# A change to a kernel

A Trainium2 kernel in raw Bass. Each change is traced through the code before it is run; then its result is given, and at the end why.

## The inputs

The reference program's inputs, by name, type and shape:

~~~text
x: float32 [100000, 16]
src: int32 [50000]
dst: int32 [50000]
edge_attr_2: float32 [50000, 2]
edge_attr_8: float32 [50000, 8]
edge_weight: float32 [50000]
node_vec1: float32 [100000, 1]
L0_gnn_weight: float32 [16]
L0_gnn_self_loop_weight: float32 []
L1_gnn_weight: float32 [4, 4, 16, 16]
L2_gnn_ln_g_n: float32 [16]
L2_gnn_ln_b_n: float32 [16]
L2_gnn_We_n: float32 [8, 128]
L2_gnn_be_n: float32 [128]
L2_gnn_Wr_n: float32 [16, 8]
L2_gnn_b_n: float32 [8]
L2_gnn_ln_g_r: float32 [16]
L2_gnn_ln_b_r: float32 [16]
L2_gnn_We_r: float32 [8, 128]
L2_gnn_be_r: float32 [128]
L2_gnn_Wr_r: float32 [16, 8]
L2_gnn_b_r: float32 [8]
L3_gnn_W_msg_tp: float32 [16, 8, 16]
L3_gnn_W_msg_lin: float32 [16, 16]
L3_gnn_W_upd_tp: float32 [16, 16, 16]
L3_gnn_W_upd_lin: float32 [16, 16]
~~~

## The kernel

This version passes the check below. Parts that the changes do not touch are left out, as marked.

~~~python
import concourse.bass as bass
from concourse import mybir
from contextlib import ExitStack
P = 128
N, E, D = 100000, 50000, 16
COLS = 784
NPAD = P * COLS
BC = 16
NB = COLS // BC
BW = BC * D
ROWS = 3
JB = 17
NBS = ROWS * JB
JW = JB * 28
CH = 112
NCH = COLS // CH
CW = CH * D
PER = CH // BC
FULL = N // COLS
LAST = N - FULL * COLS
WIDE = FULL // 16 * 16
ET = E // P
REST = E - ET * P
EC = 392
VS, GS = 14, 28
NAT = ET + 1
T = 440
G = 8
GROUPS = T // G
RING = 4
FD, FS = 21, 13
D_EW, D_SRC, D_LO, D_HI, D_REV, D_FWD = 0, 1, 2, 3, 4, 12
S_FWD, S_UV, S_DST, S_LO, S_HI = 0, 8, 10, 11, 12
T2 = 8
A9 = T2 + 1
HALF = 8
ZW = T
EPS = 1e-5
class Steps:
    def __init__(self, eng, sem):
        self.eng, self.sem, self.k = eng, sem, 0
    def did(self, instruction):
        self.k += 1
        instruction.then_inc(self.sem, 1)
    def settle(self):
        self.eng.wait_ge(self.sem, self.k)
def build_gnn(nc, x_in, src_in, dst_in, attr2_in, attr8_in, attr8_rev_in, ew_in, w0_in, slw_in, w1_in,
              g_n_in, b_n_in, We_n_in, be_n_in, Wr_n_in, bias_n_in,
# ... lines 49 to 51 left out
    ALU, ACT, AX = mybir.AluOpType, mybir.ActivationFunctionType, mybir.AxisListType
    NORM_MSG = float((D * T2) ** -0.5)
    NORM_UPD = float((D * D) ** -0.5)
    NORM_LIN = float(D ** -0.5)
    ctx = ExitStack()
    with ctx:
        def sb(name, shape, dt=f32):
            return ctx.enter_context(nc.sbuf_tensor(name, shape, dt))
        def sem(name):
            return ctx.enter_context(nc.semaphore(name))
        table = nc.dram_tensor("table", (NPAD, D), f32)
        rec_by = [nc.dram_tensor("edges_by_dst", (P * T, FD), f32),
                  nc.dram_tensor("edges_by_src", (P * T, FS), f32)]
        scan = [nc.dram_tensor(f"scan{s}", (P, T * BW), f32) for s in range(2)]
        scan_by_column = nc.dram_tensor("scan_by_column", (P, T * BW), f32)
# ... lines 67 to 77 left out
        pos = [sb(f"pos{s}", [P, EC], i32) for s in range(2)]
        rows = [sb(f"rows{k}", [P, G * D]) for k in range(RING)]
        rec = [sb(f"rec{k}", [P, G * FD]) for k in range(RING)]
        keep = [sb(f"keep{s}", [P, T]) for s in range(2)]
        last = [sb(f"last{s}", [P, NBS], i32) for s in range(2)]
# ... lines 83 to 101 left out
        def stage(words, dt=f32):
            nonlocal at
            at += words
            ap = x[:, at - words:at]
            return ap.bitcast(dt) if dt != f32 else ap
        ids = [stage(EC, i32), stage(EC, i32)]
        ew_s = stage(EC)
        a2_s, a8_s, r8_s = stage(EC * 2), stage(EC * T2), stage(EC * T2)
        ki = [stage(EC, i32) for _ in range(6)]
        OH = h[:, 0:NBS * EC // 2].bitcast(bf16).rearrange("p (j u) -> p j u", j=NBS)
        JG = NBS * GS
# ... lines 113 to 130 left out
        def late(words):
            nonlocal nat_at
            nat_at += words
            return natD[:, nat_at - words:nat_at]
        W1 = late(2048)
        W2 = [late(576), late(576)]
# ... lines 137 to 147 left out
        assert nat_at <= NAT * FD, nat_at
        sq2 = work[:, 7168:7168 + CW]
        small2 = natS[:, 4096:4096 + 4 * CH]
        outer, outerT = prod[:, 1024:1536], prod[:, 1536:2048]
        wide = [natS[:, i * 1024:(i + 1) * 1024] for i in range(4)]
        sums_in = [work[:, i * 2048:(i + 1) * 2048] for i in range(2)]
        siluT, tC = work[:, 4096:4096 + CW], work[:, 4096 + CW:4096 + 2 * CW]
        tD = natD[:, 2048:2048 + CW]
        halves = [prod[:, i * 512:(i + 1) * 512] for i in range(4)]
        in_natS = [natS[:, i * 2048:(i + 1) * 2048] for i in range(2)]
        accs = [[prod, work[:, 6144:8192]], in_natS, in_natS, [work[:, 7168:9216], in_natS[1]]]
        psK = ctx.enter_context(nc.psum_tensor("psK", [P, 2048], f32))
        psX = ctx.enter_context(nc.psum_tensor("psX", [P, 2048], f32))
        psT = psX[:, 0:512]
        psP = [psX[:, 512:1024], psX[:, 1024:1536]]
        psR = psX[:, 1536:2048]
        product_at = psP + [psK[:, 0:512], psK[:, 512:1024]]
        raw = [psR[:, 256 + i * P:256 + (i + 1) * P] for i in range(2)]
        psQ = [psX[:, 0:1024], psX[:, 1024:2048]]
        pre = [ps[:, :].rearrange("p (b c) -> p b c", c=512)[:, 0:ROWS, 0:JW] for ps in (psX, psK)]
        mixb = psK[:, 0:CW]
        means = [psX[:, i * CH:(i + 1) * CH] for i in range(2)]
        sdevs = [psX[:, 512 + i * 512:512 + i * 512 + CH] for i in range(2)]
        masks = sem("masks")
        cleared = sem("cleared")
        ids_in = sem("ids_in")
        attrs_in = sem("attrs_in")
        small_in = sem("small_in")
        weights = sem("weights")
        x_in_sem = sem("x_in")
        unstaged = sem("unstaged")
        copied = sem("copied")
        zeroed = [sem(f"zeroed{s}") for s in range(2)]
        in_block = sem("in_block")
        counted = sem("counted")
        places = [sem(f"places{s}") for s in range(2)]
        firstT = sem("firstT")
        hits = sem("hits")
        kept = sem("kept")
        placed = [sem(f"placed{s}") for s in range(2)]
        expanded = sem("expanded")
        late_in = sem("late_in")
        w4_psum = sem("w4_psum")
        w4_ready = sem("w4_ready")
        stored = sem("stored")
        dve_step = sem("dve_step")
        names = ("taken", "outer", "bandT", "bandS", "prod", "used", "preact", "silu", "hats", "hatsraw",
                 "abs", "lo", "spread", "summed", "run")
        lacks = [("outer", "bandT", "bandS", "prod", "used", "preact", "silu", "hats", "hatsraw"),
                 ("taken", "preact", "silu"),
                 ("taken", "outer", "preact", "silu", "hats", "hatsraw"),
                 ("taken", "outer", "hats", "hatsraw")]
        ed = [{n: sem(f"e{l}_{n}") for n in names if n not in lacks[l]} for l in range(4)]
        gath = [sem(f"gath{k}") for k in range(RING)]
        rec_in = [sem(f"rec{k}") for k in range(RING)]
        run_out = [sem(f"out{p}") for p in range(2)]
        nnames = ("load0", "load1", "scaled", "mixed", "relu", "took", "center", "square", "varsum", "sdev", "norm",
                  "floor", "center2", "square2", "varsum2", "store")
        lacks = [("load0", "load1", "scaled", "mixed", "relu", "took", "floor", "center2", "square2", "varsum2"),
                 ("floor", "center2", "square2", "varsum2"), ("scaled", "mixed", "varsum"),
                 ("scaled", "mixed", "relu", "floor", "center2", "square2", "varsum2")]
        nd = [{n: sem(f"n{l}_{n}") for n in nnames if n not in lacks[l]} for l in range(4)]
        unames = ("load0", "load1", "filled", "emptied", "prod", "used", "half", "preact", "silu", "resid", "done")
        up = {n: sem(f"u_{n}") for n in unames}
        root_s = {n: sem(f"r_{n}") for n in ("rows", "rowsS", "sums", "added")}
        def v3(ap, f=D):
            return ap.rearrange("p (u f) -> p u f", f=f)
        def node_rows(t):
            return t.ap().rearrange("(p c) f -> p (c f)", p=P)
        def slots(s):
            return rec_by[s].ap().rearrange("(p t) f -> p (t f)", p=P)
        def at_chunk(t, c):
            return t[:, c * CW:(c + 1) * CW]
        FIELDS = [FD, FS]
        ORDER = [0, 1, 0, 1]
        LO, HI, ROW = [D_LO, S_LO], [D_HI, S_HI], [D_SRC, S_DST]
        def field(l, k, f, n=1):
            F = FIELDS[ORDER[l]]
            return v3(rec[k][:, 0:G * F], F)[:, :, f:f + n]
        def turns(g, n):
            return g // n + 1
        def past(l, k, n):
            return l * ((GROUPS - k + n - 1) // n)
        def fetched(l, g):
            return 16 * (past(l, g % RING, RING) + turns(g, RING))
        def gathered(l, g):
            return 16 * G * (past(l, g % RING, RING) + turns(g, RING))
        def kept_runs(l, g):
            return 16 * (past(l, g % 2, 2) + turns(g, 2))
        MASKS = 12
        CLEARED = 12
        IDS = 16 * 4
        ATTRS = 16 * 8
        SMALL = 16 * 2
        WEIGHTS = 16 * (2 + 8 * 13)
        LATE = 16 * 9
        NATIVE = 16 * NAT
        def last_run(c):
            return max(GROUPS - 2, (T - 1 - (NB - PER * (c + 1))) // G)
        TWOS = COLS // 8 - GROUPS
        def root_block(g):
            return (2 * g, 2) if g < TWOS else (g + TWOS, 1)
        QUADS = CH // 4
        DEEP = 4
        LAG = DEEP - 1
        PARTS = [(0, 4), (4, 3), (7, 4), (11, 3)]
        def bank_S(c, j):
            return 8 * c + j
        def bank_U(c, j):
            return 8 * c + 4 + j
        def products(q):
            return (wide[q % DEEP].rearrange("p (u k i) -> p u k i", k=D, i=D),
                    halves[q % DEEP].rearrange("p (u k i) -> p u k i", k=D, i=D // 2))
        block = ctx.enter_context(nc.Block())
        @block.sync
        def _(sp):
            def load(o, i, signal):
                sp.dma_start(o, i).then_inc(signal, 16)
            sp.wait_ge(cleared, CLEARED)
            with nc.allow_non_contiguous_dma(reason="the last column of edges and small weights"):
                for t, a in zip(ids, (dst_in, src_in)):
                    load(t[:, 0:ET], a[0:ET * P].rearrange("(p c) -> p c", p=P), ids_in)
                    load(t[0:REST, ET:ET + 1], a[ET * P:E].rearrange("(p c) -> p c", c=1), ids_in)
                load(ew_s[:, 0:ET], ew_in[0:ET * P].rearrange("(p c) -> p c", p=P), attrs_in)
                load(ew_s[0:REST, ET:ET + 1], ew_in[ET * P:E].rearrange("(p c) -> p c", c=1), attrs_in)
                for t, a, f in ((r8_s, attr8_rev_in, T2), (a8_s, attr8_in, T2), (a2_s, attr2_in, 2)):
                    load(t[:, 0:ET * f], a[0:ET * P, :].rearrange("(p c) f -> p (c f)", p=P), attrs_in)
                    load(t[0:REST, ET * f:(ET + 1) * f], a[ET * P:E, :], attrs_in)
                def empty(s):
                    sp.dma_start(slots(s).rearrange("p (k w) -> p k w", w=ZW),
                                 zeros[:, None, :].to_broadcast([P, FIELDS[s] * T // ZW, ZW]))\
                        .then_inc(zeroed[s], 16)
                empty(0)
                load(w0[:, :], w0_in[None, :].to_broadcast([P, D]), small_in)
                load(slw1[:, :], slw_in[None, :].to_broadcast([P, 1]), small_in)
                sp.wait_ge(unstaged, 1)
                sp.wait_ge(copied, 6)
                for a, b in ((0, WIDE), (WIDE, FULL)):
                    load(x[a:b, :], x_in[a * COLS:b * COLS, :].rearrange("(p c) f -> p (c f)", c=COLS), x_in_sem)
                load(x[FULL:FULL + 1, 0:LAST * D], x_in[FULL * COLS:N, :].rearrange("(p c) f -> p (c f)", p=1),
# ... lines 288 to 305 left out
                for l in range(4):
                    s, e = ORDER[l], ed[l]
                    F = FIELDS[s]
                    def fetch(g):
                        sp.dma_start(rec[g % RING][:, 0:G * F], slots(s)[:, g * (G * F):(g + 1) * (G * F)])\
                            .then_inc(rec_in[g % RING], 16)
                    def keep_run(g):
                        sp.wait_ge(e["run"], G * g + G)
                        to = scan_by_column if l == 3 else scan[l % 2]
                        sp.dma_start(to.ap()[:, g * (G * BW):(g + 1) * (G * BW)], accs[l][g % 2])\
                            .then_inc(run_out[g % 2], 16)
                    if l < 2:
                        sp.wait_ge(placed[l], NATIVE)
                    for g in range(RING):
                        fetch(g)
                    if l == 0:
                        for v in range(8):
                            load(mlinT[0:D, D * v:D * v + D], Wmlin_in.rearrange("q h -> h q"), late_in)
                        load(v3(upd[0:D, :]), Wupd_in.rearrange("i h k -> h i k"), late_in)
                    for g in range(GROUPS - RING):
                        sp.wait_ge(e["spread"], g + 1)
                        sp.wait_ge(e["lo"], g + 1)
                        fetch(g + RING)
                        if g:
                            keep_run(g - 1)
                    def runs_out(g):
                        for q in (g - 1, g):
                            sp.wait_ge(run_out[q % 2], kept_runs(l, q))
                    def block_sums(c):
# ... lines 335 to 343 left out
                        for j in range(0, PER):
                            t = sp.value_load(last[s][0:1, bass.ds(j + c * PER, 1)], min_val=0, max_val=T - 1)
                            sp.dma_start(to[:, bass.ds(j * BW, BW)], whole.ap()[:, bass.ds(t * BW, BW)])\
                                .then_inc(signal, 16)
                    for g in range(GROUPS - RING - 1, GROUPS - 1):
                        keep_run(g)
                    sp.wait_ge(e["summed"], GROUPS * G)
                    for c in range(NCH):
                        if c == 1:
                            keep_run(GROUPS - 1)
                        if l == 0 and c % 2:
                            continue
                        runs_out(last_run(c))
                        block_sums(c)
        @block.gpsimd
        def _(pool):
            pool.memset(ident[:, :], 0.0).then_inc(masks, 1)
            pool.memset(lower[:, :], 1.0).then_inc(masks, 1)
            pool.memset(rowmask[:, :], 1.0).then_inc(masks, 1)
            pool.memset(padmask[:, :], 1.0).then_inc(masks, 1)
            pool.memset(allones[:, :], 1.0).then_inc(masks, 1)
            pool.iota(iota1[:, :], pattern=[[1, P]], base=1, channel_multiplier=0,
                      allow_small_or_imprecise_dtypes=True).then_inc(masks, 1)
            pool.iota(iotaT, pattern=[[1, T]], base=0, channel_multiplier=0,
                      allow_small_or_imprecise_dtypes=True).then_inc(masks, 1)
            pool.wait_ge(masks, 4)
            pool.affine_select(out=ident[:, :], in_=ident[:, :], compare_op=ALU.not_equal, fill=1.0, base=0,
                               pattern=[[-1, P]], channel_multiplier=1).then_inc(masks, 1)
            pool.affine_select(out=lower[:, :], in_=lower[:, :], compare_op=ALU.is_gt, fill=0.0, base=0,
                               pattern=[[1, P]], channel_multiplier=-1).then_inc(masks, 1)
            pool.affine_select(out=padmask[:, :], in_=padmask[:, :], compare_op=ALU.is_gt, fill=0.0, base=REST,
                               pattern=[[-P, 2]], channel_multiplier=-1).then_inc(masks, 1)
            pool.affine_select(out=rowmask[:, :], in_=rowmask[:, :], compare_op=ALU.is_ge, fill=0.0, base=0,
                               pattern=[[-D, 8]], channel_multiplier=1).then_inc(masks, 1)
            pool.wait_ge(masks, MASKS - 1)
            pool.affine_select(out=rowmask[:, :], in_=rowmask[:, :], compare_op=ALU.is_ge, fill=0.0, base=D - 1,
                               pattern=[[D, 8]], channel_multiplier=-1).then_inc(masks, 1)
            def place(s):
                F, nat = FIELDS[s], (natD, natS)[s]
                pool.wait_ge(zeroed[s], 16)
                pool.wait_ge(copied, 6)
                for v in range(VS):
                    pool.wait_ge(places[s], v + 1)
                    for u in range(v * GS, min(v * GS + GS, NAT)):
                        n = REST if u == ET else P
                        pool.indirect_dma_start(
                            out=rec_by[s].ap(), out_offset=bass.IndirectOffsetOnAxis(ap=pos[s][0:n, u:u + 1], axis=0),
                            in_=nat[0:n, u * F:(u + 1) * F], in_offset=None).then_inc(placed[s], 16)
            place(0)
            for l in range(4):
                e = ed[l]
                used = e[("taken", "outer", "bandT", "bandT")[l]]
                F, f = FIELDS[ORDER[l]], ROW[ORDER[l]]
                pool.wait_ge(nd[l]["store"], 16 * NCH)
                for g in range(GROUPS):
                    k = g % RING
                    pool.wait_ge(rec_in[k], fetched(l, g))
                    if g >= RING:
                        pool.wait_ge(used, g - RING + 1)
                    for u in range(G):
                        pool.indirect_dma_start(
                            out=rows[k][:, u * D:(u + 1) * D], out_offset=None, in_=table.ap(),
                            in_offset=bass.IndirectOffsetOnAxis(
                                ap=rec[k][:, u * F + f:u * F + f + 1].bitcast(i32), axis=0))\
                            .then_inc(gath[k], 16)
                if l == 0:
                    place(1)
            def finish(c):
                xs = x[:, bass.ds(c * CW, CW)]
                pool.wait_ge(up["emptied"], bank_U(c, 3) + 1)
                pool.wait_ge(up["resid"], c + 1)
                nc.gpsimd.tensor_tensor(xs, xs, tC, ALU.add).then_inc(up["done"], 1)
            def update(c, first):
                xs = x[:, bass.ds(c * CW, CW)]
                for q in range(QUADS):
                    if q == 17 and not first:
                        finish(c - 1)
                    if q == 21:
                        nc.gpsimd.tensor_tensor(xs, xs, h[:, bass.ds(c * CW, CW)], ALU.add).then_inc(up["resid"], 1)
                    w, hf = products(q)
                    pool.wait_ge(up["used"], c * QUADS + (q + 1))
                    nc.gpsimd.tensor_tensor(hf, w[:, :, :, 0:8], w[:, :, :, 8:16], ALU.add).then_inc(up["half"], 1)
            update(0, True)
            for c in range(1, NCH):
                update(c, False)
        @block.tensor
        def _(pe):
            pe.wait_ge(masks, MASKS)
            def count(s):
                if s:
                    pe.wait_ge(kept, 1)
                for w, ps in ((allones, psX), (lower, psK)):
                    for b in range(ROWS):
                        if w is allones:
                            pe.wait_ge(in_block, ROWS * s + (b + 1))
                        for v in range(VS):
                            k = nc.tensor.matmul(v3(ps[:, b * 512:b * 512 + JW], GS), w[:, :],
                                                 OH[:, b * JB:(b + 1) * JB, v * GS:(v + 1) * GS],
                                                 start=v == 0, stop=v == VS - 1)
                    k.then_inc(counted, 1)
                pe.wait_ge(places[s], VS)
                nc.tensor.transpose(psK[:, 0:P], first128, ident[:, :]).then_inc(firstT, 1)
                pe.wait_ge(hits, s + 1)
                nc.tensor.matmul(psK[:, 512:512 + T], onesf, hitT, start=True, stop=True).then_inc(firstT, 1)
            count(0)
            count(1)
            pe.wait_ge(kept, 2)
            for l in range(4):
                e = ed[l]
                if l == 1:
                    pe.wait_ge(expanded, 1)
                if l == 2:
                    parts = [(s, 64 * q, 64, W2[s][:, q * 288:(q + 1) * 288]) for s in range(2) for q in range(2)]
                elif l == 3:
                    parts = [(0, 64 * m, 64, W3[:, m * 512:(m + 1) * 512]) for m in range(2)]
                else:
                    parts = []
                n = len(parts)
# ... lines 462 to 474 left out
                def sums(q, half):
                    if half == 0:
                        pe.wait_ge(e["spread"], q + 1)
                        pe.wait_ge(e["lo"], q + 1)
                    if q:
                        pe.wait_ge(e["run"], q * G + (4 * half + 4 - G))
                    sums_of(q, range(4 * half, 4 * half + 4))
                def late_product(g, m):
                    s, row, high, w = parts[m]
                    if g == 1:
                        pe.wait_ge(e["used"], m + 1)
                    elif g > 1:
                        pe.wait_ge(e["run"], (g - 2) * G + 2 * (m - 1))
                    nc.tensor.matmul(psK[:, (m - 2) * 512:(m - 2) * 512 + w.shape[1]],
                                     featT[row:row + high, s * P:(s + 1) * P], w[row:row + high, :],
                                     start=True, stop=True).then_inc(e["prod"], 1)
                def upper_sums(g):
                    pe.wait_ge(e["spread"], g)
                    pe.wait_ge(e["lo"], g)
                    if g > 1:
                        pe.wait_ge(e["run"], (g - 1) * G)
                    sums_of(g - 1, range(4, 8))
                def lower_sums(g):
                    for b in range(2):
                        pe.wait_ge(e["used"], g * n + 3 + b)
                        sums_of(g - 1, (2 * b, 2 * b + 1))
                def product(g, m):
                    s, row, high, w = parts[m]
                    if g:
                        pe.wait_ge(e["used"], (g - 1) * n + (m + 1))
                    nc.tensor.matmul(psP[m % 2][:, 0:w.shape[1]], featT[row:row + high, s * P:(s + 1) * P],
                                     w[row:row + high, :],
                                     start=True, stop=True).then_inc(e["prod"], 1)
                def root_rows(g):
                    pe.wait_ge(root_s["rows"], g + 1)
                    for b in range(root_block(g)[1]):
                        nc.tensor.transpose(psT[:, 256 + b * P:256 + (b + 1) * P], rootH[:, b * P:(b + 1) * P],
                                            ident[:, :])
                def root_products(g):
                    pe.wait_ge(root_s["rowsS"], g + 1)
                    if g:
                        pe.wait_ge(root_s["added"], g)
                    for b in range(root_block(g)[1]):
                        for s in range(2):
                            kk = nc.tensor.matmul(psR[:, b * P:(b + 1) * P],
                                                  rootT[:, (2 * s + b) * P:(2 * s + b + 1) * P],
                                                  Wroot[s], start=s == 0, stop=s == 1)
                    kk.then_inc(root_s["sums"], 1)
                def outer_products(g):
                    pe.wait_ge(e["outer"], g + 1)
                    for m in range(4):
                        a = nc.tensor.transpose(psT[:, m * P:(m + 1) * P], outer[:, m * P:(m + 1) * P], ident[:, :])
                    a.then_inc(e["bandT"], 1)
                    pe.wait_ge(e["bandS"], g + 1)
                    if g:
                        pe.wait_ge(e["used"], g)
                    for m in range(4):
                        a = nc.tensor.matmul(psP[0][:, m * P:(m + 1) * P], outerT[:, m * P:(m + 1) * P], W1[:, 0:P],
                                             start=True, stop=True)
                    a.then_inc(e["prod"], 1)
                for g in range(GROUPS):
                    k = g % RING
                    if l == 1:
                        outer_products(g)
                    elif l:
                        pe.wait_ge(gath[k], gathered(l, g))
                        if l == 2:
                            root_rows(g)
                        nc.tensor.transpose(psT[:, (k % 2) * P:(k % 2 + 1) * P], rows[k][:, :], ident[:, :])\
                            .then_inc(e["bandT"], 1)
                        pe.wait_ge(e["bandS"], g + 1)
                        for m in range(2):
                            product(g, m)
                    if l == 2:
                        for m in range(2, 4):
                            late_product(g, m)
                        root_products(g)
                        if g:
                            upper_sums(g)
                            lower_sums(g)
                    elif g:
                        for half in range(2):
                            sums(g - 1, half)
                sums(GROUPS - 1, 0)
                sums(GROUPS - 1, 1)
                if l == 1:
                    pe.wait_ge(late_in, LATE)
                    nc.tensor.matmul(psR[:, 0:256], mlinT[0:D, :], upd[0:D, :], start=True, stop=True)\
                        .then_inc(w4_psum, 1)
                    pe.wait_ge(w4_ready, 1)
            def next_bank(n):
                if n >= 4:
                    pe.wait_ge(up["emptied"], n - 3)
                return (n % 4) * 512
            def silu_rows(c, j):
                pe.wait_ge(up["silu"], 2 * c + (1 + j // 2))
                o = next_bank(bank_S(c, j))
                b0, nb = PARTS[j]
                for b in range(nb):
                    k = nc.tensor.transpose(psK[:, o + b * P:o + (b + 1) * P], tC[:, (b0 + b) * P:(b0 + b + 1) * P],
                                            ident[:, :])
                k.then_inc(up["filled"], 1)
            def step_update(c, j):
                o = next_bank(bank_U(c, j))
                b0, nb = PARTS[j]
                for b in range(nb):
                    k = nc.tensor.matmul(psK[:, o + b * P:o + (b + 1) * P],
                                         siluT[:, (b0 + b) * P:(b0 + b + 1) * P], Wfin, start=True, stop=True)
                k.then_inc(up["filled"], 1)
            def step(c, first):
                for q in range(QUADS):
                    if not first:
                        if q in (1, 2, 6, 7):
                            silu_rows(c - 1, (1, 2, 6, 7).index(q))
                        if q in (9, 10, 12, 13):
                            step_update(c - 1, (9, 10, 12, 13).index(q))
                    if q == 0:
                        pe.wait_ge(up[f"load{c % 2}"], (c // 2 + 1) * (16 * PER))
                    if not first or q >= 2:
                        pe.wait_ge(up["used"], c * QUADS + (q - 1))
                    for j in range(2):
# ... lines 596 to 608 left out
        def _(act):
            S = nc.scalar
# ... lines 611 to 619 left out
            def square(n, c, which=""):
                act.wait_ge(n["center" + which], c + 1)
                S.activation(sq2 if which else sq[c % 2], at_chunk(h, c), ACT.Square).then_inc(n["square" + which], 1)
            def root(n, c):
                act.wait_ge(n["varsum"], c + 1)
                S.activation(sdevs[c % 2], var, ACT.Sqrt, bias=eps[:, :], scale=1.0 / D).then_inc(n["sdev"], 1)
            def store(n, c):
                act.wait_ge(n["norm"], c + 1)
                act.dma_start(at_chunk(node_rows(table), c), at_chunk(h, c)).then_inc(n["store"], 16)
            def nodes(l):
                n = nd[l]
                def scaled(c):
                    if c:
                        act.wait_ge(n["took"], c)
                    S.activation(mixb, at_chunk(h, c), ACT.Copy, scale=slw1[:, :]).then_inc(n["scaled"], 1)
                def relu(c):
                    act.wait_ge(n["mixed"], c + 1)
                    S.activation(mixb, mixb, ACT.Relu).then_inc(n["relu"], 1)
                def odd_sums(c):
                    for q in (last_run(c) - 1, last_run(c)):
                        act.wait_ge(run_out[q % 2], kept_runs(0, q))
                    if c >= 2:
                        act.wait_ge(n["mixed"], c - 1)
                    for j in range(0, PER):
                        t = act.value_load(last[0][0:1, bass.ds(j + c * PER, 1)], min_val=0, max_val=T - 1)
                        act.dma_start(tin[1][:, bass.ds(j * BW, BW)], scan[0].ap()[:, bass.ds(t * BW, BW)])\
                            .then_inc(n["load1"], 16)
                if l == 2:
                    def root2(c):
                        act.wait_ge(n["varsum2"], c + 1)
                        S.activation(sdev2, total2, ACT.Sqrt).then_inc(n["sdev"], 1)
                    for c in range(NCH + 2):
# ... lines 652 to 660 left out
                        if c >= 2:
                            store(n, c - 2)
                    return
                if l == 1:
                    act.wait_ge(ed[0]["run"], GROUPS * G)
                    scaled(0)
                    act.wait_ge(ed[0]["summed"], GROUPS * G)
                    odd_sums(1)
                for c in range(NCH + 1):
# ... lines 670 to 681 left out
            def edges(l):
                e = ed[l]
                def hat_factors(g):
                    k = g % RING
                    act.wait_ge(rec_in[k], fetched(l, g))
                    hv = hats[g % 2][:, :].rearrange("p (u c n) -> p u c n", c=2, n=4)
                    for m in range(4):
                        a = S.activation(hv[:, :, :, m], field(l, k, S_UV, 2), ACT.Abs, scale=1.5,
                                         bias=hatb[:, m:m + 1])
                    a.then_inc(e["hatsraw"], 1)
                    act.wait_ge(e["hatsraw"], g + 1)
                    S.activation(hats[g % 2][:, :], hats[g % 2][:, :], ACT.Relu, scale=-1.0, bias=one[:, :])\
                        .then_inc(e["hats"], 1)
                def partition_of(g):
                    to = at_lo[g % 2]
                    act.wait_ge(rec_in[g % RING], fetched(l, g))
                    if g >= 2:
                        act.wait_ge(e["summed"], (g - 1) * G)
                    for t in range(G):
                        a = S.activation(to[:, t * P:(t + 1) * P], iota1[:, :], ACT.Abs,
                                         bias=field(l, g % RING, LO[ORDER[l]])[:, t, :])
                    a.then_inc(e["abs"], 1)
                    act.wait_ge(e["abs"], g + 1)
                    S.activation(to, to, ACT.Relu, scale=-1.0, bias=one[:, :]).then_inc(e["lo"], 1)
                def root_rows(g):
                    o, nb = root_block(g)
                    S.activation(rootH[:, 0:nb * P], h[:, o * P:(o + nb) * P], ACT.Copy).then_inc(root_s["rows"], 1)
                def features(g):
                    act.wait_ge(e["bandT"], g + 1)
                    if l == 1:
                        S.activation(outerT, psT, ACT.Copy).then_inc(e["bandS"], 1)
                        return
                    ps = psT[:, (g % 2) * P:(g % 2 + 1) * P]
                    if l == 2:
# ... lines 716 to 721 left out
                    if l == 2:
# ... lines 723 to 726 left out
                        a.then_inc(root_s["rowsS"], 1)
                        if g + 1 < GROUPS:
                            root_rows(g + 1)
                if l == 1:
                    hat_factors(0)
                elif l == 2:
                    root_rows(0)
                for g in range(GROUPS):
                    if l:
                        features(g)
                    if l == 1 and g + 1 < GROUPS:
                        hat_factors(g + 1)
                    partition_of(g)
# ... lines 740 to 767 left out
            HW = CW // 2
            def emptied(n, out, j, scale=1.0):
                act.wait_ge(up["filled"], n + 1)
                b0, nb = PARTS[j]
                o = (n % 4) * 512
                return S.activation(out[:, b0 * P:(b0 + nb) * P], psK[:, o:o + nb * P], ACT.Copy, scale=scale)\
                    .then_inc(up["emptied"], 1)
            def silu(c, half):
                act.wait_ge(up["preact"], 2 * c + (half + 1))
                S.activation(tC[:, half * HW:(half + 1) * HW], tD[:, half * HW:(half + 1) * HW], ACT.Silu,
                             scale=NORM_UPD).then_inc(up["silu"], 1)
            def move(c, j):
                emptied(bank_S(c, j), siluT, j)
            def take_update(c, j):
                emptied(bank_U(c, j), tC, j, NORM_LIN)
            def store_out(c):
                for a, b in ((0, WIDE), (WIDE, FULL)):
                    act.dma_start(out[a * COLS:b * COLS, :].rearrange("(p c) f -> p (c f)", c=COLS)
                                  [:, bass.ds(c * CW, CW)], x[a:b, bass.ds(c * CW, CW)]).then_inc(stored, 16)
            def step(c, first):
# ... lines 788 to 795 left out
                if not first:
                    act.wait_ge(up["done"], c)
                silu(c, 0)
                if not first:
                    store_out(c - 1)
            for g in (GROUPS - 2, GROUPS - 1):
                act.wait_ge(run_out[g % 2], kept_runs(3, g))
            step(0, True)
# ... lines 804 to 809 left out
            move(NCH - 1, 3)
            act.wait_ge(up["done"], NCH)
            store_out(NCH - 1)
            act.dma_start(out[FULL * COLS:N, :].rearrange("(p c) f -> p (c f)", p=1),
# ... lines 814 to 816 left out
        def _(dve):
            V = nc.vector
            own = Steps(dve, dve_step)
            def clear(t, value=0.0):
                V.memset(t, value).then_inc(cleared, 1)
# ... lines 822 to 837 left out
            def bc(ap, f=D):
                return ap[:, :, None].to_broadcast([P, ap.shape[1], f])
            def keys(s):
                n = ids[s]
# ... lines 842 to 859 left out
            def sort(s):
# ... lines 861 to 871 left out
                A, B, C, I = tiny
# ... lines 873 to 875 left out
                def b4(t):
                    return t.rearrange("p (b j) -> p b j", b=ROWS)
                dve.wait_ge(counted, 2 * s + 1)
                own.did(V.tensor_reduce(b4(A), all4, AX.X, ALU.add))
# ... lines 880 to 930 left out
            def load_wait(n, c):
                dve.wait_ge(n[f"load{c % 2}"], 16 * PER * (c // 2 + 1))
            def mean_of(t, m):
                own.did(V.tensor_reduce(m, v3(t), AX.X, ALU.add))
            def center(t, m, c, done):
                V.scalar_tensor_tensor(v3(at_chunk(h, c)), bc(m), -1.0 / D, v3(t), ALU.mult, ALU.add).then_inc(done, 1)
            def nodes(l):
                n = nd[l]
                if l == 2:
                    return nodes_twice(n)
                def mix(c):
                    load_wait(n, c)
                    dve.wait_ge(n["scaled"], c + 1)
                    V.tensor_tensor(mixb, mixb, tin[c % 2], ALU.add).then_inc(n["mixed"], 1)
# ... lines 945 to 972 left out
            def nodes_twice(n):
                for c in range(NCH + 2):
# ... lines 975 to 980 left out
                    if c >= 2:
                        dve.wait_ge(n["square2"], c - 1)
                        own.did(V.tensor_reduce(var, v3(sq2), AX.X, ALU.add))
                    if c < NCH or c >= 2:
                        own.settle()
                    if c >= 2:
                        V.scalar_tensor_tensor(total2, var, 1.0 / D, floor2, ALU.mult, ALU.add)\
                            .then_inc(n["varsum2"], 1)
                    if c < NCH:
                        center(xs, means[c % 2], c, n["center"])
                    if 1 <= c <= NCH:
                        dve.wait_ge(n["square"], c)
                        if c >= 2:
                            dve.wait_ge(n["varsum2"], c - 1)
                        own.did(V.tensor_reduce(var, v3(sq[(c - 1) % 2]), AX.X, ALU.add))
                        dve.wait_ge(n["relu"], c)
                        own.did(V.tensor_reduce(mean2, v3(uA), AX.X, ALU.add))
                        own.settle()
                        V.tensor_scalar(floor2, var, EPS / D, EPS * EPS, ALU.mult, ALU.add).then_inc(n["floor"], 1)
                        dve.wait_ge(n["floor"], c)
                        center(uA, mean2, c - 1, n["center2"])
                    if c >= 2:
                        hs = at_chunk(h, c - 2)
                        dve.wait_ge(n["sdev"], c - 1)
                        own.did(V.reciprocal(sdev2, sdev2))
                        own.settle()
                        V.tensor_tensor(v3(hs), v3(hs), bc(sdev2), ALU.mult).then_inc(n["norm"], 1)
            def edges(l):
                s, e = ORDER[l], ed[l]
                acc = accs[l]
                def columns(g):
                    dve.wait_ge(rec_in[g % RING], fetched(l, g))
                    own.did(V.tensor_tensor(v3(at_hi[g % 2][:, :], BC), iota16[:, None, :].to_broadcast([P, G, BC]),
                                            field(l, g % RING, HI[s]).to_broadcast([P, G, BC]), ALU.is_equal))
                def spread_out(g):
                    par = g % 2
                    V.tensor_tensor(spread[par].rearrange("p (u c f) -> p u c f", c=BC, f=D),
                                    v3(at_hi[par][:, :], BC)[:, :, :, None].to_broadcast([P, G, BC, D]),
                                    v3(raw[par])[:, :, None, :].to_broadcast([P, G, BC, D]), ALU.mult)\
                        .then_inc(e["spread"], 1)
                def run(q):
                    par = q % 2
                    for t in range(G):
                        if l == 2:
                            if t == 0:
                                dve.wait_ge(e["summed"], q * G + G)
                        elif t % 4 == 0:
                            dve.wait_ge(e["summed"], q * G + (t + 4))
                        if t == 0 and q >= 2:
                            dve.wait_ge(run_out[par], kept_runs(l, q - 2))
                        if t or q:
                            dve.wait_ge(e["run"], q * G + t)
                        was = acc[par][:, (t - 1) * BW:t * BW] if t else acc[1 - par][:, (G - 1) * BW:G * BW]
                        V.scalar_tensor_tensor(acc[par][:, t * BW:(t + 1) * BW], was,
                                               keep[s][:, q * G + t:q * G + t + 1], psK[:, t * BW:(t + 1) * BW],
                                               ALU.mult, ALU.add).then_inc(e["run"], 1)
                def hat_of(k, coordinate):
                    return hats[k % 2][:, :].rearrange("p (u c n) -> p u c n", c=2, n=4)[:, :, coordinate, :]
                def outer_rows(g):
                    k = g % RING
                    dve.wait_ge(e["hats"], g + 1)
                    dve.wait_ge(gath[k], gathered(l, g))
                    V.tensor_tensor(outer.rearrange("p (u b i) -> p u b i", b=4, i=D),
                                    v3(rows[k][:, :])[:, :, None, :].to_broadcast([P, G, 4, D]),
                                    hat_of(k, 1)[:, :, :, None].to_broadcast([P, G, 4, D]), ALU.mult)\
                        .then_inc(e["outer"], 1)
                def messages(g):
                    k, par = g % RING, g % 2
                    if l == 0:
                        dve.wait_ge(gath[k], gathered(l, g))
                        V.tensor_tensor(v3(raw[par]), v3(rows[k][:, :]),
                                        field(l, k, D_EW).to_broadcast([P, G, D]), ALU.mult).then_inc(e["taken"], 1)
                        columns(g)
                        dve.wait_ge(e["taken"], g + 1)
                        own.did(V.tensor_tensor(v3(raw[par]), v3(raw[par]),
                                                w0[:, None, :].to_broadcast([P, G, D]), ALU.mult))
                    elif l == 1:
                        columns(g)
                        dve.wait_ge(e["prod"], g + 1)
                        V.tensor_tensor(prod[:, 0:512].rearrange("p (u o a) -> p u o a", o=D, a=4),
                                        psP[0].rearrange("p (u o a) -> p u o a", o=D, a=4),
                                        hat_of(k, 0)[:, :, None, :].to_broadcast([P, G, D, 4]), ALU.mult)\
                            .then_inc(e["used"], 1)
                        dve.wait_ge(e["used"], g + 1)
                        own.did(V.tensor_reduce(v3(raw[par]), prod[:, 0:512].rearrange("p (u o a) -> p u o a", o=D, a=4),
                                                AX.X, ALU.add))
                        if g + 1 < GROUPS:
                            outer_rows(g + 1)
                    elif l == 2:
                        columns(g)
                        for m in range(4):
                            side, q = m // 2, m % 2
                            dve.wait_ge(e["prod"], g * 4 + (m + 1))
                            at = field(l, k, D_REV if side else D_FWD, A9)[:, 4 * q:4 * q + 4, None, :]
                            V.tensor_tensor(prod[:, m * 288:(m + 1) * 288]
                                            .rearrange("p (u o t) -> p u o t", o=HALF, t=A9),
                                            product_at[m][:, 0:288].rearrange("p (u o t) -> p u o t", o=HALF, t=A9),
                                            at.to_broadcast([P, 4, HALF, A9]), ALU.mult).then_inc(e["used"], 1)
                        dve.wait_ge(e["used"], g * 4 + 4)
                        dve.wait_ge(root_s["sums"], g + 1)
                        for side in range(2):
                            own.did(V.tensor_reduce(v3(raw[par])[:, :, side * HALF:(side + 1) * HALF],
                                                    prod[:, side * 576:(side + 1) * 576]
                                                    .rearrange("p (u o t) -> p u o t", o=HALF, t=A9), AX.X, ALU.add))
                    else:
                        columns(g)
                        for m in range(2):
                            dve.wait_ge(e["prod"], g * 2 + (m + 1))
                            V.tensor_tensor(prod[:, m * 512:(m + 1) * 512].rearrange("p (u h j) -> p u h j", h=D, j=T2),
                                            psP[m % 2].rearrange("p (u h j) -> p u h j", h=D, j=T2),
                                            field(l, k, S_FWD, T2)[:, 4 * m:4 * m + 4, None, :]
                                            .to_broadcast([P, 4, D, T2]), ALU.mult).then_inc(e["used"], 1)
                        dve.wait_ge(e["used"], g * 2 + 2)
                        V.tensor_reduce(v3(basis), prod[:, 0:1024].rearrange("p (u h j) -> p u h j", h=D, j=T2),
                                        AX.X, ALU.add).then_inc(e["preact"], 1)
                def root(g):
                    o, nb = root_block(g)
                    xs = x[:, o * P:(o + nb) * P]
                    dve.wait_ge(root_s["sums"], g + 1)
                    V.tensor_tensor(xs, xs, psR[:, 0:nb * P], ALU.add).then_inc(root_s["added"], 1)
                    dve.wait_ge(root_s["added"], g + 1)
                    V.tensor_tensor(v3(xs), v3(xs), bias16[:, None, :].to_broadcast([P, nb * 8, D]), ALU.add)
                if l == 1:
# ... lines 1104 to 1106 left out
                if l == 1:
                    outer_rows(0)
                for g in range(GROUPS):
                    messages(g)
                    if l == 3:
# ... lines 1112 to 1118 left out
                    if l == 2:
                        root(g)
                run(GROUPS - 1)
            dve.wait_ge(masks, MASKS)
            own.did(V.tensor_scalar(iota16[:, :], iota1[:, 0:BC], -1.0, None, ALU.add))
# ... lines 1124 to 1143 left out
            def halved(c, q):
                dve.wait_ge(up["half"], c * QUADS + (q + 1))
                k = V.tensor_reduce(v3(tD[:, 64 * q:64 * q + 64]), products(q)[1], AX.X, ALU.add)
                if (q + 1) % (QUADS // 2) == 0:
                    k.then_inc(up["preact"], 1)
# ... lines 1149 to 1168 left out
            for j, (b0, nb) in enumerate(PARTS):
# ... lines 1170 to 1173 left out
                k = V.scalar_tensor_tensor(xs, psK[:, o:o + nb * P], NORM_LIN, xs, ALU.mult, ALU.add)
            k.then_inc(up["done"], 1)
_INS = ["x", "src", "dst", "edge_attr_2", "edge_attr_8", "edge_attr_8_reversed", "edge_weight", "L0_gnn_weight",
        "L0_gnn_self_loop_weight", "L1_gnn_weight", "L2_gnn_ln_g_n", "L2_gnn_ln_b_n", "L2_gnn_We_n",
# ... lines 1178 to 1180 left out
def kernel(**inputs):
# ... lines 1182 to 1188 left out
    for name in _INS:
        a = _np.ascontiguousarray(inputs[name])
        a = a.reshape(a.shape or (1,))
        arrays[f"in_{name}_dram"] = a
        args.append(nc.dram_tensor(f"in_{name}_dram", a.shape, _mybir.dt.from_np(a.dtype), kind="ExternalInput").ap())
    out = nc.dram_tensor("out_0_dram", (N, D), _mybir.dt.float32, kind="ExternalOutput").ap()
    build_gnn(nc, *args, out)
    r = _run(nc, [arrays], core_ids=[0])
    return r.results[0]["out_0_dram"]
~~~

## The check

Each version is built for the chip and then run in the instruction-level simulator with its race detector on. The run must end, and the outputs must be finite and agree with the reference within bounds. A version can fail by a data race, a semaphore race, a deadlock, NaN or inf, wrong values, a read of memory that it has not written, or a refusal by the build. The simulator fills memory that was never written with NaN and refuses most reads of bytes that still belong to an earlier tile. The race detector takes semaphore waits and drains, with what follows from them, as order. Queue order serves between TensorE's matmuls and transposes, except in the row-tile case below; on another engine it does not order a compute instruction's write after an earlier compute instruction's read, whatever the distance. It also counts as data races, when nothing orders them, two engines on one PSUM bank and 32-partition quadrant, reads included; two matmuls from different row tiles of one tiling mode into one bank and quadrant; and two Pool instructions in which different Q7 cores both read or both write the same 16 partitions, the cores being counted from each operand's start partition. A wait on an engine's compute instruction covers its earlier compute instructions. Most reads of SBUF or PSUM bytes last written under another tensor's name are refused, padding included.

## Change 1, to the kernel above

~~~diff
--- before.py
+++ after.py
@@ -401,6 +401,8 @@
                     if g >= RING:
                         pool.wait_ge(used, g - RING + 1)
                     for u in range(G):
+                        if u >= 2:
+                            pool.wait_ge(gath[k], gathered(l, g) - 16 * (G - u + 1))
                         pool.indirect_dma_start(
                             out=rows[k][:, u * D:(u + 1) * D], out_offset=None, in_=table.ap(),
                             in_offset=bass.IndirectOffsetOnAxis(
~~~

### Trace

1. The diff has one hunk, in the Pool block's loop over `l`, `g`, `u`. Before each gather with `u >= 2` it adds `pool.wait_ge(gath[k], gathered(l, g) - 16 * (G - u + 1))`. It touches only semaphore `gath[k]`, k = g % RING. No buffer, bank, shape or index changes, and no increment is added.

2. The threshold. `gathered(l, g)` is `16 * G * (past(l, g % RING, RING) + turns(g, RING))`, with G = 8, RING = 4, GROUPS = 55. `past` per layer is 14 for k = 0, 1, 2 and 13 for k = 3, which matches 55 groups over four slots. Let B = gathered(l, g) - 128, the total from all earlier turns of the slot. The new threshold is B + 128 - 16(9 - u) = B + 16(u - 1).

3. First trip, l = 0, g = 0, k = 0: B = 0. Gathers u = 0 and u = 1 are issued without the new wait, each with `.then_inc(gath[k], 16)`. At u = 2 the wait is for 16; at u = 3, 32; at u = 7, 96. Middle trip, l = 1, g = 22, k = 2: past 14, turns 6, gathered = 128 * 20 = 2560, B = 2432; u = 2 waits for 2448. Last trip, l = 3, g = 54, k = 2: past 42, turns 14, gathered = 7168, B = 7040; u = 7 waits for 7136.

4. Can the wait starve? Before the wait at u, u gathers of the turn have been issued, giving at most B + 16u, against a need of B + 16(u - 1). The gathers need nothing further from Pool once issued, and earlier turns supply B. The need is one DMA below the supply on every trip, so no hang follows from these counts.

5. Is B itself settled when a turn starts? For g >= 4 Pool waits on `used` (`taken`, `outer`, or `bandT`), whose producer for group g - 4 ran after a wait on `gathered(l, g - 4)`: for l = 0 `dve.wait_ge(gath[k], gathered(l, g))` precedes `taken`; for l = 1 it precedes `outer`; for l = 2, 3 `pe.wait_ge(gath[k], gathered(l, g))` precedes the transpose that signals `bandT`. So earlier turns of the same layer have landed in full. Between layers `nd[l]["store"]` follows node work that consumes the earlier layer's sums, though part of `nodes` is left out. In the very first turn B is 0 with nothing earlier, so that turn needs no such argument.

6. Which increments meet the wait at u = 2 of the first turn? Gathers 0 and 1 both write `gath[0]`, and nothing on Pool stands between their issues: the new guard begins at u = 2, and `rec_in` and `used` come before the loop. Both may be in flight. The threshold 16 is half of their joint 32. The Trainium skill, in "DMA: Bandwidth & Descriptors", states that a DMA's 16 counts are posted separately by engines that finish independently, and that with two DMAs in flight on one semaphore an intermediate wait can pass on early counts of the later one. Thus eight counts from gather 0 and eight from gather 1 satisfy the wait as well as sixteen from gather 0.

7. Could Pool's queue order settle it? The same page says DMAs on one queue are not ordered in completion, and that only the full increment shows landing. Both gathers go through Pool, yet neither waits for the other. The ambiguity stands.

8. Does it persist for later u? At u = 3 the wait is for 32 with three gathers issued, 48 possible; gather 2 was issued after a value of 16 that does not identify its source. Each later wait likewise leaves one gather's worth of slack, through u = 7.

9. Does the existing consumer wait show the same pattern? DVE and TensorE wait for `gathered(l, g)`, the sum of every gather issued to the slot so far; the next turn is held behind the consumer by `used`. That full total has one possible set of increments. The new thresholds alone are partial sums.

10. Data: each gather writes its own 16 columns of `rows[k]`, and readers still wait for the full total, so neither values nor data order depends on the new wait.

11. Weighing: starvation and wrong data are closed by steps 4 and 10. The wait at u = 2 of l = 0, g = 0 asks for a partial count from two unordered DMAs, on every schedule. The forecast is a semaphore race report at that first wait.

Verdict before the run: it fails with a semaphore race (chance of passing: 7 in 100).

### Result

The version failed with a semaphore race.

~~~text
SemaphoreRace: Pool (I-4999) waits for semaphore $164 gath0 >= 16, which can be met by Pool (I-4993) (incremented it to 16) and also by Pool (I-4996) (incremented it to 32): on hardware the wait may pass after either.
~~~

## Trying a fix

Step 6 found this fault: I-4993 and I-4996 are gathers 0 and 1, raising `gath0` ($164) to 16 and 32, and I-4999 waits for 16 before gather 2. With all gathers of a turn kept on the one semaphore `gath[k]`, the repair needs totals of everything issued; waiting once per pair supplies them and keeps two gathers in flight.

~~~diff
--- before.py
+++ after.py
@@ -402,6 +402,6 @@
                         pool.wait_ge(used, g - RING + 1)
                     for u in range(G):
-                        if u >= 2:
-                            pool.wait_ge(gath[k], gathered(l, g) - 16 * (G - u + 1))
+                        if u >= 2 and u % 2 == 0:
+                            pool.wait_ge(gath[k], gathered(l, g) - 16 * (G - u))
                         pool.indirect_dma_start(
                             out=rows[k][:, u * D:(u + 1) * D], out_offset=None, in_=table.ap(),
~~~

At u = 2, 4, 6 the threshold is the earlier turns' total plus 16u, exactly what has been issued, so every increment is needed and later ones follow the wait. The turn still has at most two gathers in flight. Slack is now zero, but nothing issued needs Pool again, so no deadlock follows. Earlier turns are settled through `used` and, between layers, likely through `store`; the consumers' full totals are unchanged. Chance of passing: 94 in 100.

The patched version passed the check.

The run confirms that waiting at `u` = 2, 4 and 6 for everything issued on `gath[k]` removes the report; the patched version was not run on a chip. It cures the fault and gives the bound of two gathers in flight per turn. Change 1 did not ensure that bound, so "still" above holds only of its aim: with the early counts of step 6, gather 2 could be issued before gather 0 or gather 1 had landed. It gives up an overlap: gather 2 now waits for gather 1 as well as gather 0. The word "likely" about `store` between layers rests on left-out lines.

## Why change 1 failed

A wait for a partial total is sound if each increment that it does not count is ordered after the wait, or after the increments that it does count. At the first added wait, the second gather's increment is ordered in neither way. The message names both increments as able to meet the wait, and the Trainium skill's page "DMA: Bandwidth & Descriptors" warns of such early counts when two DMAs in flight share one semaphore.

Before the change, the waits on `gath[k]` asked only for full totals, and within a layer `used` held the next turn behind them. Across layers, which step 9 passes over, the order comes through `store` and partly left-out lines.

On a chip the early pass is real but harmless to the data by the code: gathers write disjoint columns of `rows[k]`, and readers wait for the full total.

The trace in hindsight. The forecast was right, and step 6 decided it. Step 2's 14 and 13, step 3's 2560, 2448, 7168 and 7136, and the threshold B + 16(u - 1) agree with the code when recounted. Step 8 holds as well: the later waits had the same slack, and the patched version mends them too.

The failing run settles only that the wait at u = 2 of the first turn is refused. Step 10, that data order does not depend on the new wait, agrees with the code, but no run shows it for a chip. Step 5 leaned in part on left-out lines of `nodes`, as it said; the verdict did not need it.

To carry over. When a wait for a partial total is added on a semaphore that several DMAs increment, look at each increment that the wait does not count: it must be ordered after the wait, or after the increments that the wait counts. If one is ordered after neither, the wait does not say which of the DMAs has landed.
